# A change to a kernel

A Trainium2 kernel in raw Bass. Each change is traced through the code before it is run; then its result is given, and at the end why.

## The inputs

From the reference program:

~~~python
kernel_name = 'mk_decoder_postln_d1_seqx_r4_871be3'
~~~

The reference program's inputs, by name, type and shape:

~~~text
x: float32 [4, 1024, 256]
ctx_1024: float32 [4, 154, 256]
L0_attn_Wq: float32 [16, 256, 64]
L0_attn_Wk: float32 [16, 256, 64]
L0_attn_Wv: float32 [16, 256, 64]
L0_attn_Wp: float32 [1024, 256]
L0_attn_bp: float32 [256]
L0_xattn_conv_w: float32 [4, 256, 256]
L0_xattn_conv_b: float32 [256]
L0_ffn_Wg: float32 [256, 8]
L0_ffn_W1: float32 [8, 256, 1024]
L0_ffn_W2: float32 [8, 1024, 256]
~~~

## The kernel

This version passes the check below. Parts that the changes do not touch are left out, as marked.

~~~python
import concourse.bass as bass
from concourse import mybir
from contextlib import ExitStack
F32 = mybir.dt.float32
F32R = mybir.dt.float32r
ACT = mybir.ActivationFunctionType
ALU = mybir.AluOpType
AX = mybir.AxisListType
P = 128
BANK = 512
HILO = 2
QK_BITES = 4
V_BITES = 4
IT_BITES = 2 * QK_BITES + V_BITES
Q0, Q1, K0, K1 = range(QK_BITES)
BITE_SLOTS = ((1, 2, 3, 5), (1, 2, 3, 5, 6, 7, 9, 10))
def bites_to(pair, of_it):
    return IT_BITES * of_it + (QK_BITES if pair == 0 else IT_BITES)
def v_bites_to(of_it):
    return IT_BITES * of_it + QK_BITES + V_BITES
def wait(eng, sem, value):
    if isinstance(value, int) and value <= 0:
        return
    eng.wait_ge(sem, value)
def wait_then(eng, sem, value, passed):
    wait(eng, sem, value)
    if not isinstance(value, int):
        eng.sem_inc(passed, 1)
def build_constants(nc, ctx):
    ident = ctx.enter_context(nc.sbuf_tensor("ident", [P, P], F32))
    ident_zeroed = ctx.enter_context(nc.semaphore("ident_zeroed"))
# ... lines 32 to 38 stand in the diff
    HP = TILES
    CH = BANK // P
    PAIR_T = 2 * TILES
    IT_T = 2 * PAIR_T
    ITS = B * H // 4
    PER_BATCH = H // 4
    NT = ITS * IT_T
    PAIRS = 2 * ITS
    SCALE = E ** -0.5
    CHUNKS = NT // CH
    T_PAIRS = TILES // 2
    GROUPS = B * T_PAIRS
# ... lines 51 to 76 stand in the diff
        v_st = sb("v_st", [P, 3, HP, 2, HILO, E], F32R)
        probs = sb("probs", [P, 2, N])
        pT_hi = sb("pT_hi", [P, 2, HP, BANK], F32R)
        pT_lo = sb("pT_lo", [P, 2, HP, BANK], F32R)
        oT = sb("oT", [P, 2, BANK])
        o_sum = sb("o_sum", [P, CH, E])
# ... lines 83 to 86 left out
        scores = [ctx.enter_context(nc.psum_tensor(f"scores{i}", [P, N], F32)) for i in range(2)]
        pT_ps = [ctx.enter_context(nc.psum_tensor(f"pT_ps{i}", [P, CH, P], F32)) for i in range(2)]
        av_ps = ctx.enter_context(nc.psum_tensor("av_ps", [P, BANK], F32))
        misc_ps = ctx.enter_context(nc.psum_tensor("misc_ps", [P, BANK], F32))
# ... lines 91 to 116 left out
        qk_laid = sem("qk_laid")
# ... lines 118 to 129 left out
        o_stored = sem("o_stored")
        bite_ready = sem("bite_ready")
        bite_hi_done = sem("bite_hi_done")
        bite_lo_done = sem("bite_lo_done")
# ... lines 134 to 144 left out
        def exists(it, tt, ahead=0):
# ... lines 146 to 156 left out
        def _(sp):
# ... lines 158 to 170 left out
            def move_v(it):
                wait_then(sp, bite_lo_done, v_bites_to(it), const[3])
# ... lines 173 to 175 left out
            def load_xT(batch):
                sp.dma_start(xT[:, :, :, :].rearrange("p a k n -> p (a k n)").bitcast(F32),
                             xT_parts[bass.ds(batch, 1)].rearrange("b p a k n -> p (b a k n)")
                             ).then_inc(xT_loaded, 16)
# ... lines 180 to 190 stand in the diff
            def store_o(g, par, batch, head):
                wait_then(sp, o_done, 4 * (g + 1), const[3])
                sp.dma_start(o_dram[bass.ds(batch, 1), :, bass.ds(head * E, 2 * E)]
                             .rearrange("b (t p) n -> p (b t) n", p=P), o_out[:, par]).then_inc(o_stored, 16)
            def step(it, s):
# ... lines 196 to 202 left out
                if not (isinstance(it, int) and g == 0):
                    if s == 0:
                        prev = it - 1
# ... lines 206 to 212 left out
                if s == 0 and not final:
                    wait_then(sp, bite_ready, bites_to(1, it), const[3])
                    load_xT(nxt // PER_BATCH)
            def store_xT(b):
                sp.wait_ge(xT_low_done, T_PAIRS * (b + 1))
                for part in range(HILO):
                    sp.dma_start(xT_parts[b, :, part], xT_place(b)[part].bitcast(F32)).then_inc(xT_stored[b], 16)
            def load_x(b):
                wait(sp, x_transposed, T_PAIRS * (b - 1))
                sp.dma_start(x_tok[b % 2], x[b].rearrange("(t p) d -> p t d", p=P)).then_inc(x_in[b], 16)
            load_x(0)
            load_w(0, 0)
            load_wv(0, 0)
# ... lines 226 to 232 stand in the diff
            for b in range(B):
                sp.wait_ge(xT_stored[b], 16 * HILO)
            for s in range(2):
                step(0, s)
            with sp.Fori(1, ITS - 1) as it:
                for s in range(2):
# ... lines 239 to 244 stand in the diff
        def _(pool):
            def split_w(g, read):
                wait(pool, w_loaded, 4 * 16 * (g + 1))
                wait_then(pool, bite_ready, read, const[3])
                pool.tensor_copy(w_hi[:, :, :, :], w_raw[:, :, :, :]).then_inc(w_split_hi, 1)
                wait(pool, w_split_hi, g + 1)
                pool.tensor_tensor(w_lo[:, :, :, :], w_raw[:, :, :, :], w_hi[:, :, :, :].bitcast(F32),
                                   ALU.subtract).then_inc(w_split, 1)
            def split_wv(it):
                wait(pool, wv_loaded, 2 * 16 * (it + 1))
                wait_then(pool, bite_ready, v_bites_to(it - 1), const[3])
# ... lines 256 to 268 left out
            split_wv(0)
            split_w(1, bites_to(0, 0))
# ... lines 271 to 276 stand in the diff
                wait(pe, fold_read, folds)
                wait(pe, bite_lo_done, bites)
            def bite(g, k, of_it, bank):
                if k < QK_BITES:
# ... lines 281 to 283 left out
                    for n, (w, part) in enumerate(((w_hi, 0), (w_lo, 0), (w_hi, 1))):
                        for kc in range(KC):
                            last = pe.matmul(bank[:, :], w[:, i, kc, :], xT[:, part, kc, cols],
# ... lines 287 to 382 left out
        def _(act):
# ... lines 384 to 394 left out
            def exp(it, tt):
                T = it * IT_T + tt
                wait(act, max_ready, T + 1)
                wait(act, pT_ready, 2 * (T - 1))
                act.activation(probs[:, tt % 2, :], scores[tt % 2][:, :], ACT.Exp,
                               bias=neg_max[:, tt % 4:tt % 4 + 1],
                               accum_out=row_sum[:, tt % IT_T:tt % IT_T + 1]).then_inc(probs_ready, 1)
            def slot(it, tt):
                T = it * IT_T + tt
                pair, u = divmod(tt, PAIR_T)
                first = isinstance(it, int) and it == 0
# ... lines 406 to 408 left out
                if tt % CH == 0 and (not first or tt >= 2 * CH) and exists(it, tt, -2 * CH):
                    c = it * (IT_T // CH) + tt // CH - 2
# ... lines 411 to 416 stand in the diff
                    c = it * (IT_T // CH) + tt // CH
                    if tt % CH == 0:
                        wait(act, av_ready, c - 1)
                    for half in range(2):
                        wait(act, pT_ready, 2 * T + half + 1)
                        act.activation(pT_hi[:, (tt // CH) % 2, half * CH:(half + 1) * CH,
                                             (tt % CH) * P:(tt % CH + 1) * P],
                                       pT_ps[half][:, :, :], ACT.Copy).then_inc(pT_hi_done, 1)
# ... lines 425 to 435 left out
        def _(dve):
# ... lines 437 to 452 left out
            def slot(it, tt):
# ... lines 454 to 479 left out
                if exists(it, tt):
                    if first and tt in (0, CH):
                        dve.wait_ge(xT_stored[1 + tt // CH], 16 * HILO)
                    for half in range(2):
# ... lines 484 to 486 left out
                        dve.tensor_tensor(pT_lo[where], pT_ps[half][:, :, :], pT_hi[where].bitcast(F32),
                                          ALU.subtract).then_inc(pT_lo_done, 1)
            for kind, n in FIRST_WORK:
                if kind == "bite":
                    bite_lo(n, n, FIRST_BANKS[n % 2])
                else:
                    b, i = divmod(n, T_PAIRS)
                    cols = slice(i * 2 * P, (i + 1) * 2 * P)
                    dve.wait_ge(xT_high_done, n + 1)
                    dve.tensor_tensor(xT_place(b)[1][:, :, cols], xT_ps[n % 2],
                                      xT_place(b)[0][:, :, cols].bitcast(F32), ALU.subtract).then_inc(xT_low_done, 1)
# ... lines 498 to 504 stand in the diff
    S = ctx_in.shape[1]
    RATE = conv_w.shape[0]
    TILES = B * N // P
    TB = N // P
    HALF = N // 2
    TC = (S - RATE) // RATE + 1
    KC = D // P
    EX = Wg.shape[1]
    CAP = N // EX
    HT = HALF // P
    CT, CP = divmod(HALF - TC, P)
# ... lines 516 to 528 stand in the diff
            return ctx.enter_context(nc.sbuf_tensor(name, shape, dt))
        def psum(name, shape):
# ... lines 531 to 544 stand in the diff
        root = sb("root1", [P, 2])
        scale = sb("scale1", [P, 2])
        cw = sb("cw", [P, RATE, KC, D])
        wg = sb("wg", [P, KC, EX])
        old_T = sb("old_T", [P, RATE, KC, P])
# ... lines 550 to 554 left out
        before = sb("before", [P, P])
# ... lines 556 to 578 left out
        inside = sb("inside", [P, TB, EX])
        kept = sb("kept", [P, TB, EX])
# ... lines 581 to 598 stand in the diff
        oT_hi_done = sem("oT_hi_done")
        oT_lo_done = sem("oT_lo_done")
        y_ready = sem("y1_ready")
        z_done = sem("z1_done")
        stats_done = sem("stats1_done")
        moments_done = sem("moments1_done")
        root_done = sem("root1_done")
        scale_done = sem("scale1_done")
        x1_done = sem("x1_done")
        weights_in = sem("weights_in")
        moved = [sem(f"moved{b}") for b in range(B)]
# ... lines 610 to 612 left out
        old_placed = sem("old_placed")
        comp_ready = sem("comp_ready")
        sum_done = sem("sum_done")
        comp_added = sem("comp_added")
# ... lines 617 to 627 left out
        count_read = sem("count_read")
# ... lines 629 to 632 left out
        x1_b = x1[:, :, :].rearrange("p (b t) d -> p b t d", b=B)
        x2_b = x2[:, :, 0:D].rearrange("p (b t) d -> p b t d", b=B)
        MOVES = 4
        NEW = 3
        CONSTS = 8
        def stages(s):
# ... lines 639 to 659 stand in the diff
                sp.dma_start(x2_b[CP:P, b, CT, :], conv_b.rearrange("(a n) -> a n", a=1).broadcast_to([TC, D])
# ... lines 661 to 671 stand in the diff
                                         ((slice(0, P - SM), HT, TB - 1), (slice(SM, P), HT + 1)),
                                         ((slice(P - SM, P), HT, TB - 2), (slice(0, SM), HT + 2))):
# ... lines 674 to 688 stand in the diff
                pool.wait_ge(x_in[b], 16)
                pool.tensor_tensor(x1_b[:, b], x1_b[:, b], bias, ALU.add).then_inc(xb_done, 1)
                if b == 0:
                    pool.memset(old_T[:, :, :, :], 0.0).then_inc(old_cleared, 1)
# ... lines 693 to 698 left out
                    pool.memset(x2[:, :, GATE + 1:], 0.0).then_inc(consts_set, 1)
# ... lines 700 to 704 left out
                                       compare_op=ALU.is_gt, fill=0.0, base=0, pattern=[[1, EX], [-1, EX]],
                                       channel_multiplier=0).then_inc(consts_set, 1)
# ... lines 707 to 714 stand in the diff
                            out=xe_dram[:, :], out_offset=bass.IndirectOffsetOnAxis(ap=send_to[:, t:t + 1], axis=0),
                            in_=x2[:, t, :], in_offset=None).then_inc(sent, 16)
            pool.wait_ge(sent, 16 * TILES)
        @block.tensor
        def _(pe):
            def transposes(b, k):
                if k == OLD:
                    pe.wait_ge(x1_done, TB * b + HT + 2)
                    wait(pe, x2T_done, TB // 2 * b)
                    for kc in range(KC):
                        for t in range(2):
                            last = pe.transpose(old_ps[:, kc, t * P:(t + 1) * P],
                                                x1_b[:, b, HT + t, kc * P:(kc + 1) * P], ident[:, :])
                    last.then_inc(old_ready, 1)
# ... lines 729 to 738 stand in the diff
                if 0 <= i < TB // 2:
                    pe.wait_ge(x2_done, TB * b + 2 * i + 2)
                    wait(pe, x2T_done, TB // 2 * b + i)
                    for t in range(2):
                        for kc in range(KC):
                            last = pe.transpose(wide_ps[:, t, kc, :],
                                                x2_b[:, b, 2 * i + t, kc * P:(kc + 1) * P], ident[:, :])
                    last.then_inc(x2T_ready, 1)
            def products(b, k):
# ... lines 748 to 754 stand in the diff
                                             start=(kc == 0), stop=(kc == KC - 1))
                    last.then_inc(logits_ready, 1)
                if k == GATES:
# ... lines 758 to 763 left out
            for s in range(SLOTS):
                if s < TILES:
# ... lines 766 to 793 stand in the diff
                    act.wait_ge(moments2_done, TB * (b + 1))
                    act.activation(root2[:, :], moments2[:, :, 1], ACT.Sqrt, bias=eps[:, :]).then_inc(root2_done, 1)
                i = k - X2T
                if 0 <= i < TB // 2:
# ... lines 798 to 800 left out
                    act.activation(x2T[:, :, :, :], wide_ps[:, :, :, :], ACT.Copy).then_inc(x2T_done, 1)
                if k == GATES:
                    act.wait_ge(shifted, b + 1)
                    act.activation(gates[:, :, :], logits[:, :, :], ACT.Exp).then_inc(exp_done, 1)
# ... lines 805 to 817 stand in the diff
        def _(dve):
            steps = [0]
# ... lines 820 to 827 left out
            def place_old(b):
# ... lines 829 to 831 left out
                for kc in range(KC):
                    last = dve.tensor_copy(old_T[:, :, kc, CP:P],
# ... lines 834 to 847 stand in the diff
                    dve.bn_aggr(moments2[:, t, :], stats2[:, t, :]).then_inc(moments2_done, 1)
            def norm(b):
                dve.wait_ge(root2_done, b + 1)
                step(dve.reciprocal(scale2[:, :], root2[:, :]))
                for t in range(TB):
                    dve.tensor_scalar(x2_b[:, b, t, :], x2_b[:, b, t, :], moments2[:, t, 0:1],
                                      scale2[:, t:t + 1], ALU.subtract, ALU.mult).then_inc(x2_done, 1)
            def choose(b):
                dve.wait_ge(logits_ready, TB // 2 * (b + 1))
                step(dve.tensor_reduce(top[:, :], logits_ps, AX.X, ALU.max))
                dve.tensor_tensor(logits[:, :, :], logits_ps, spread(top), ALU.subtract).then_inc(shifted, 1)
# ... lines 859 to 875 left out
            def find_rows(b):
# ... lines 877 to 907 left out
                step(dve.tensor_tensor(row[:, :], row[:, :], place[:, :], ALU.add))
                dve.tensor_copy(send_to[:, tiles], row[:, :]).then_inc(rows_ready, 1)
            for s in range(SLOTS):
                for b, k in stages(s):
                    if k == PLACES:
# ... lines 913 to 926 stand in the diff
                        place_old(b)
                    elif k == NORM:
                        norm_stats(b)
                    elif k == NORM + 1:
# ... lines 931 to 949 stand in the diff
    ROWL = xe_dram.shape[1]
    ID, GATE = D, D + 1
    R = B * N // EX
    RT = R // P
    XE_RING = 3
    assert R == BANK
    ident = const[0]
    with ExitStack() as ctx:
        def sb(name, shape, dt=F32):
            return ctx.enter_context(nc.sbuf_tensor(name, shape, dt))
        def sem(name):
# ... lines 961 to 968 stand in the diff
        h = split_pair("h", [P, HC, R])
        y = sb("y", [P, 2, RT, D])
        eps = sb("eps3", [P, 1])
        stats = sb("stats3", [P, 2, RT, 6])
        moments = sb("moments3", [P, 2, RT, 2])
        root = sb("root3", [P, 2, RT])
        scale = sb("scale3", [P, 2, RT])
# ... lines 976 to 985 stand in the diff
        xeT_done = sem("xeT_done")
# ... lines 987 to 990 left out
        y_ready = sem("y_ready")
        z_done = sem("z3_done")
        sent = [sem(f"out_sent{i}") for i in range(2)]
        eps_set = sem("eps3_set")
        stats_done = sem("stats3_done")
        moments_done = sem("moments3_done")
        root_done = sem("root3_done")
        scale_done = sem("scale3_done")
# ... lines 999 to 1007 left out
        def _(sp):
            def load_xe(e):
                wait_sent(sp, e - XE_RING)
                sp.dma_start(xe[:, e % XE_RING], xe_dram[e * R:(e + 1) * R, :].rearrange("(t p) d -> p t d", p=P)
                             ).then_inc(xe_in[e % XE_RING], 16)
            load_xe(0)
# ... lines 1014 to 1036 stand in the diff
                    token = xe[:, e % XE_RING, t, ID:ID + 1].bitcast(mybir.dt.uint32)
# ... lines 1038 to 1046 stand in the diff
                    send(e - 1)
            send(EX - 1)
# ... lines 1049 to 1051 left out
        def _(pe):
            def transpose_rows(e):
                pe.wait_ge(xe_in[e % XE_RING], 16 * (e // XE_RING + 1))
                wait(pe, xeT_done, e)
                for k in range(KC):
                    for t in range(RT):
                        last = pe.transpose(xeT_ps[:, k, t * P:(t + 1) * P], xe[:, e % XE_RING, t, k * P:(k + 1) * P],
# ... lines 1059 to 1061 left out
            for e in range(EX):
# ... lines 1063 to 1074 left out
                pe.wait_ge(w2_split, e + 1)
                wait(pe, z_done, RT * e)
                for chunks in (range(LAST), range(LAST, HC)):
                    pe.wait_ge(h_done, HC * e + chunks[-1] + 1)
                    for t in range(RT):
                        for c in chunks:
                            for i, (a, b) in enumerate(products):
                                last = pe.matmul(y_ps[t][:, :], h[a][:, c, t * P:(t + 1) * P], w2[b][:, c, :],
                                                 start=(c == 0 and i == 0), stop=(c == LAST and i == 2))
                        if chunks[-1] == LAST:
                            last.then_inc(y_ready, 1)
# ... lines 1086 to 1098 stand in the diff
                act.activation(xeT[0][:, :, :], xeT_ps[:, :, :], ACT.Copy).then_inc(xeT_hi_done, 1)
            def take_root(e):
                act.wait_ge(eps_set, 1)
                act.wait_ge(moments_done, RT * (e + 1))
# ... lines 1103 to 1111 stand in the diff
                    act.wait_ge(h_ready, n + 1)
                    wait(act, h_done, n - 1)
# ... lines 1114 to 1123 left out
        def _(dve):
# ... lines 1125 to 1166 left out
def build(nc, x, ctx_in, Wq, Wk, Wv, Wp, bp, conv_w, conv_b, Wg, W1, W2, out):
    B, N, D = x.shape
    H, _, E = Wq.shape
    HID = W1.shape[2]
    TILES = B * N // P
    ROWL = D + 4
    xT_parts = nc.dram_tensor("xT_parts", [B, P, HILO, D // P, N], F32, kind="Internal").ap()
    o_dram = nc.dram_tensor("o_tokens", [B, N, H * E], F32, kind="Internal").ap()
# ... lines 1175 to 1188 stand in the diff
    import numpy as _np
    import concourse.bacc as _bacc
# ... lines 1191 to 1194 left out
    for name in _INS:
        a = _np.ascontiguousarray(inputs[name])
        arrays[f"in_{name}_dram"] = a
        args.append(nc.dram_tensor(f"in_{name}_dram", a.shape, _mybir.dt.from_np(a.dtype), kind="ExternalInput").ap())
    shape = inputs['x'].shape
    args.append(nc.dram_tensor("out_dram", shape, _mybir.dt.float32, kind="ExternalOutput").ap())
# ... lines 1201 to 1203 left out
~~~

## The check

Each version is built for the chip and then run in the instruction-level simulator with its race detector on. The run must end, and the outputs must be finite and agree with the reference within bounds. A version can fail by a data race, a semaphore race, a deadlock, NaN or inf, wrong values, a read of memory that it has not written, or a refusal by the build. The simulator fills memory that was never written with NaN and refuses most reads of bytes that still belong to an earlier tile.

## Change 1, to the kernel above

~~~diff
--- before.py
+++ after.py
@@ -32,7 +32,7 @@
     ident_ready = ctx.enter_context(nc.semaphore("ident_ready"))
     passed = ctx.enter_context(nc.semaphore("passed"))
     return ident, ident_zeroed, ident_ready, passed
-def build_attention(nc, x, xT_parts, Wq, Wk, Wv, o_dram, const):
+def build_attention(nc, x, xT_parts, Wq, Wk, Wv, o_dram, const, xT, qk_hi, qk_lo, early):
     B, _, _, KC, N = xT_parts.shape
     H, D, E = Wq.shape
     TILES = N // P
@@ -51,26 +51,23 @@
     ASM = 12
     assert 2 * E == P and HP == 8 and SCALE == 0.125
     ident, ident_zeroed, ident_ready, _ = const
-    FIRST_WORK = [("x^T", g) for g in range(T_PAIRS)]
-    for k in range(QK_BITES + V_BITES):
-        FIRST_WORK.append(("bite", k))
-        done = T_PAIRS + (GROUPS - T_PAIRS) * max(0, k - 1) // (QK_BITES + V_BITES - 2)
-        upto = T_PAIRS + (GROUPS - T_PAIRS) * k // (QK_BITES + V_BITES - 2)
-        FIRST_WORK += [("x^T", g) for g in range(done, min(upto, GROUPS)) if k > 0]
+    FIRST_WORK = [("x^T", g) for g in range(T_PAIRS)] + [("bite", k) for k in range(QK_BITES)]
+    rest = iter(range(T_PAIRS, GROUPS))
+    FIRST_WORK += [("x^T", next(rest)) for _ in range(T_PAIRS)]
+    for k in range(V_BITES):
+        FIRST_WORK.append(("bite", QK_BITES + k))
+        FIRST_WORK += [("x^T", next(rest)) for _ in range((GROUPS - 2 * T_PAIRS) // V_BITES)]
     with ExitStack() as ctx:
         def sb(name, shape, dt=F32):
             return ctx.enter_context(nc.sbuf_tensor(name, shape, dt))
         def sem(name):
             return ctx.enter_context(nc.semaphore(name))
-        xT = sb("xT", [P, HILO, KC, N], F32R)
         w_raw = sb("w_raw", [P, 2, KC, 2 * E])
         w_hi = sb("w_hi", [P, 2, KC, 2 * E], F32R)
         w_lo = sb("w_lo", [P, 2, KC, 2 * E], F32R)
         wv_raw = sb("wv_raw", [P, KC, 4 * E])
         wv_hi = sb("wv_hi", [P, KC, 4 * E], F32R)
         wv_lo = sb("wv_lo", [P, KC, 4 * E], F32R)
-        qk_hi = sb("qk_hi", [P, 2, N], F32R)
-        qk_lo = sb("qk_lo", [P, 2, N], F32R)
         q_st = sb("q_st", [P, 2, 2, N], F32R)
         k_hh = sb("k_hh", [P, 2, 2, N], F32R)
         k_ll = sb("k_ll", [P, 2, 2, N], F32R)
@@ -180,11 +177,17 @@
             def lay_out(g, par, bites):
                 wait_then(sp, bite_lo_done, bites, const[3])
                 wait(sp, scores_ready, PAIR_T * (g - 1))
+                lay_out_q(par)
+                lay_out_k(par)
+            lo, hi = slice(0, E), slice(E, P)
+            def lay_out_q(par):
                 for h in range(2):
                     rows = slice(h * E, (h + 1) * E)
-                    lo, hi = slice(0, E), slice(E, P)
                     for dst, src in ((q_st[lo, par, h], qk_hi[rows, 0]), (q_st[hi, par, h], qk_lo[rows, 0])):
                         sp.dma_start(dst.bitcast(F32), src.bitcast(F32)).then_inc(qk_laid, 16)
+            def lay_out_k(par):
+                for h in range(2):
+                    rows = slice(h * E, (h + 1) * E)
                     for buf, src in ((k_hh, qk_hi[rows, 1]), (k_ll, qk_lo[rows, 1])):
                         for half in (lo, hi):
                             sp.dma_start(buf[half, par, h].bitcast(F32), src.bitcast(F32)).then_inc(qk_laid, 16)
@@ -226,7 +229,10 @@
             load_x(1)
             load_w(1, 2)
             load_x(2)
-            lay_out(0, 0, bites_to(0, 0))
+            sp.wait_ge(bite_lo_done, K0)
+            lay_out_q(0)
+            sp.wait_ge(bite_lo_done, QK_BITES)
+            lay_out_k(0)
             load_x(3)
             for b in (1, 2, 3, 0):
                 store_xT(b)
@@ -239,6 +245,11 @@
                     step(it, s)
             for s in range(2):
                 step(ITS - 1, s)
+            sp.wait_ge(qk_laid, 16 * ASM * PAIRS)
+            early.load_wp(sp)
+            sp.wait_ge(o_stored, 16 * (PAIRS - 1))
+            early.load_o(sp, 0)
+            early.load_o(sp, 1)
             store_o(PAIRS - 1, 1, B - 1, H - 2)
             sp.wait_ge(o_stored, 16 * PAIRS)
         @block.gpsimd
@@ -271,6 +282,7 @@
             step(0)
             with pool.Fori(1, ITS - 1) as it:
                 step(it)
+            early.split_wp_low(pool)
         @block.tensor
         def _(pe):
             def misc_free(folds, bites):
@@ -411,6 +423,9 @@
                     wait(act, av_ready, c + 1)
                     wait(act, fold_ready, c - 1)
                     act.activation(oT[:, (tt // CH) % 2, :], av_ps[:, :], ACT.Copy).then_inc(oT_done, 1)
+                if isinstance(it, int) and it == ITS - 1 and tt == IT_T - CH:
+                    act.wait_ge(bite_ready, bites_to(1, it))
+                    early.split_wp_high(act)
                 if exists(it, tt, 1):
                     exp(it, tt + 1)
                 if exists(it, tt):
@@ -498,7 +513,56 @@
             maximum(0, 0)
             maximum(0, 1)
             run(dve, slot)
-def build_project_route(nc, o_dram, x, Wp, bp, ctx_in, conv_w, conv_b, Wg, x2, xe_dram, weights, const):
+class ForProjection:
+    RING = 3
+    TILES = 2
+    def __init__(self, nc, ctx, xT, qk_hi, qk_lo, o_dram, Wp):
+        HE, D = Wp.shape
+        CC = HE // P
+        self.o_rows = o_dram.rearrange("b n c -> (b n) c")
+        self.wp_rows = Wp.rearrange("(e c h) n -> h e c n", h=2, c=CC)
+        flat = [xT[:, part].rearrange("p k n -> p (k n)") for part in range(HILO)]
+        self.wp_hi, self.wp_lo = [f.rearrange("p (c d) -> p c d", c=CC) for f in flat]
+        self.wp_raw = (qk_hi[:, :, :].rearrange("p a n -> p (a n)").bitcast(F32)
+                       .rearrange("p (c d) -> p c d", c=CC))
+        self.o_tok = [qk_lo[:, i].bitcast(F32) for i in range(self.TILES)]
+        self.wp_in = ctx.enter_context(nc.semaphore("wp_in"))
+        self.wp_hi_done = ctx.enter_context(nc.semaphore("wp_hi_done"))
+        self.wp_split = ctx.enter_context(nc.semaphore("wp_split"))
+        self.o_in = [ctx.enter_context(nc.semaphore(f"o_in{i}")) for i in range(self.RING)]
+    def load_wp(self, sp):
+        for h in range(2):
+            sp.dma_start(self.wp_raw[h * (P // 2):(h + 1) * (P // 2), :, :], self.wp_rows[h]).then_inc(self.wp_in, 16)
+    def load_o(self, sp, s):
+        sp.dma_start(self.o_tok[s % self.RING], self.o_rows[s * P:(s + 1) * P, :]).then_inc(self.o_in[s % self.RING], 16)
+    def split_wp_high(self, act):
+        act.wait_ge(self.wp_in, 32)
+        act.activation(self.wp_hi, self.wp_raw, ACT.Copy).then_inc(self.wp_hi_done, 1)
+    def split_wp_low(self, pool):
+        pool.wait_ge(self.wp_hi_done, 1)
+        pool.tensor_tensor(self.wp_lo, self.wp_raw, self.wp_hi.bitcast(F32), ALU.subtract).then_inc(self.wp_split, 1)
+class ExpertWeights:
+    def __init__(self, nc, ctx, W1, W2):
+        _, D, HID = W1.shape
+        self.W1, self.W2 = W1, W2
+        shapes = ([P, D // P, HID], [P, HID // P, D])
+        self.raw = [ctx.enter_context(nc.sbuf_tensor(f"w{i + 1}_raw", s, F32)) for i, s in enumerate(shapes)]
+        self.high = [ctx.enter_context(nc.sbuf_tensor(f"w{i + 1}_hi", s, F32R)) for i, s in enumerate(shapes)]
+        self.low = [ctx.enter_context(nc.sbuf_tensor(f"w{i + 1}_lo", s, F32R)) for i, s in enumerate(shapes)]
+        self.loaded = [ctx.enter_context(nc.semaphore(f"w{i + 1}_in")) for i in range(2)]
+        self.high_done = [ctx.enter_context(nc.semaphore(f"w{i + 1}_hi_done")) for i in range(2)]
+        self.split = [ctx.enter_context(nc.semaphore(f"w{i + 1}_split")) for i in range(2)]
+    def load(self, sp, i, e):
+        W = (self.W1, self.W2)[i]
+        sp.dma_start(self.raw[i][:, :, :], W[e].rearrange("(k p) n -> p k n", p=P)).then_inc(self.loaded[i], 16)
+    def split_high(self, act, i, e):
+        act.wait_ge(self.loaded[i], 16 * (e + 1))
+        act.activation(self.high[i][:, :, :], self.raw[i][:, :, :], ACT.Copy).then_inc(self.high_done[i], 1)
+    def split_low(self, pool, i, e):
+        pool.wait_ge(self.high_done[i], e + 1)
+        pool.tensor_tensor(self.low[i][:, :, :], self.raw[i][:, :, :], self.high[i][:, :, :].bitcast(F32),
+                           ALU.subtract).then_inc(self.split[i], 1)
+def build_project_route(nc, o_dram, x, bp, ctx_in, conv_w, conv_b, Wg, x2, xe_dram, early, weights, const):
     B, N, D = x.shape
     HE = o_dram.shape[2]
     CC = HE // P
@@ -516,13 +580,13 @@
     MT, MP = divmod(N - S, P)
     SC = S - P * (TB - 1 - MT)
     SM = S % P
-    RING = 3
-    STAGES = 12
+    RING = early.RING
+    LAG = 2
+    STAGES = 14
     SLOTS = TILES + STAGES
-    OLD, COMP, NORM, X2T, GATES, PLACES = 1, 2, 3, 5, 9, 10
+    MOVE, OLD, COMP, NORM, X2T, GATES, PLACES = 3, 4, 5, 5, 8, 12, 13
     assert CT == HT - 1 and MT == TB - 2 and CP + TC == P and SC + MP == P and S == P + SM and MP + SM == P
     ident, _, _, _ = const
-    w1_raw, w2_raw, expert_w_in, W1, W2 = weights
     ID, GATE = D, D + 1
     with ExitStack() as ctx:
         def sb(name, shape, dt=F32):
@@ -531,14 +595,12 @@
             return ctx.enter_context(nc.psum_tensor(name, shape, F32))
         def sem(name):
             return ctx.enter_context(nc.semaphore(name))
-        wp_raw = sb("wp_raw", [P, CC, D])
-        wp_hi = sb("wp_hi", [P, CC, D], F32R)
-        wp_lo = sb("wp_lo", [P, CC, D], F32R)
+        wp_hi, wp_lo, wp_split, o_in = early.wp_hi, early.wp_lo, early.wp_split, early.o_in
         bp_all = sb("bp_all", [P, D])
         eps = sb("eps", [P, 1])
-        o_tok = sb("o_tok", [P, RING, HE])
-        oT_hi = sb("oT_hi", [P, 2, CC, P], F32R)
-        oT_lo = sb("oT_lo", [P, 2, CC, P], F32R)
+        o_tok = early.o_tok + [sb("o_tok", [P, HE])[:, :]]
+        oT_hi = sb("oT_hi", [P, LAG + 1, CC, P], F32R)
+        oT_lo = sb("oT_lo", [P, LAG + 1, CC, P], F32R)
         x1 = sb("x1", [P, TILES, D])
         stats = sb("stats1", [P, 2, 6])
         moments = sb("moments1", [P, 2, 2])
@@ -581,18 +643,16 @@
         row = sb("row", [P, TB])
         send_to = sb("send_to", [P, TILES], mybir.dt.uint32)
         oT_ps = [psum(f"oT_ps{i}", [P, CC, P]) for i in range(2)]
-        y_ps = [psum(f"y1_ps{i}", [P, D]) for i in range(2)]
+        y_banks = [psum(f"y1_ps{i}", [P, BANK]) for i in range(2)]
+        y_ps = [bank[:, 0:D] for bank in y_banks]
+        comp_ps = y_banks[0][:, D:2 * D]
         wide_ps = psum("wide_ps", [P, 2, KC, P])
         thin_ps = psum("thin_ps", [P, BANK])
         old_ps = wide_ps[:, :, :, :].rearrange("p a k n -> p (a k n)").rearrange("p (k n) -> p k n", k=KC)
         logits_ps = thin_ps[:, 0:TB * EX].rearrange("p (t e) -> p t e", t=TB)
         total_ps = thin_ps[:, TB * EX:(TB + 1) * EX]
-        wp_in = sem("wp_in")
         bp_in = sem("bp_in")
         consts_set = sem("consts_set")
-        wp_hi_done = sem("wp_hi_done")
-        wp_split = sem("wp_split")
-        o_in = [sem(f"o_in{i}") for i in range(RING)]
         x_in = [sem(f"x1_x_in{b}") for b in range(B)]
         xb_done = sem("xb_done")
         oT_ready = sem("oT_ready")
@@ -639,21 +699,15 @@
             return [(b, s - TB * (b + 1)) for b in range(B) if 0 <= s - TB * (b + 1) < STAGES]
         @block.sync
         def _(sp):
-            o_rows = o_dram.rearrange("b n c -> (b n) c")
             def load_o(s):
                 wait(sp, oT_ready, s - RING + 1)
-                sp.dma_start(o_tok[:, s % RING, :], o_rows[s * P:(s + 1) * P, :]).then_inc(o_in[s % RING], 16)
-            load_o(0)
-            load_o(1)
-            wp_rows = Wp.rearrange("(e c h) n -> h e c n", h=2, c=CC)
-            for h in range(2):
-                sp.dma_start(wp_raw[h * (P // 2):(h + 1) * (P // 2), :, :], wp_rows[h]).then_inc(wp_in, 16)
+                sp.dma_start(o_tok[s % RING], early.o_rows[s * P:(s + 1) * P, :]).then_inc(o_in[s % RING], 16)
+            load_o(2)
             for b in range(B):
                 sp.dma_start(x1_b[:, b], x[b].rearrange("(t p) d -> p t d", p=P)).then_inc(x_in[b], 16)
                 if b == 0:
                     sp.dma_start(bp_all[:, :], bp.rearrange("(a n) -> a n", a=1).broadcast_to([P, D])
                                  ).then_inc(bp_in, 16)
-                    load_o(2)
             sp.dma_start(cw[:, :, :, :], conv_w.rearrange("r (k p) d -> p r k d", p=P)).then_inc(weights_in, 16)
             sp.dma_start(wg[:, :, :], Wg.rearrange("(k p) e -> p k e", p=P)).then_inc(weights_in, 16)
             for b in range(B):
@@ -661,11 +715,13 @@
                              ).then_inc(new_in[b], 16)
                 sp.dma_start(x2_b[MP:P, b, MT, :], ctx_in[b, 0:SC, :]).then_inc(new_in[b], 16)
                 sp.dma_start(x2_b[:, b, TB - 1, :], ctx_in[b, SC:S, :]).then_inc(new_in[b], 16)
+            for i in range(2):
+                weights.load(sp, i, 0)
             for s in range(SLOTS):
                 if s + RING < TILES:
                     load_o(s + RING)
                 for b, k in stages(s):
-                    if k == COMP:
+                    if k == MOVE:
                         sp.wait_ge(x1_done, TB * (b + 1))
                         for dst, src in (((slice(0, P - TC), 0, HT), (slice(TC, P), 0)),
                                          ((slice(P - TC, P), 0, HT - 1), (slice(0, TC), 1)),
@@ -674,15 +730,10 @@
                             n = dst[2] - dst[1]
                             sp.dma_start(x2_b[dst[0], b, dst[1]:dst[2], :], x1_b[src[0], b, src[1]:src[1] + n, :]
                                          ).then_inc(moved[b], 16)
-            sp.dma_start(w1_raw[:, :, :], W1[0].rearrange("(k p) h -> p k h", p=P)).then_inc(expert_w_in[0], 16)
-            sp.dma_start(w2_raw[:, :, :], W2[0].rearrange("(c p) d -> p c d", p=P)).then_inc(expert_w_in[1], 16)
         @block.gpsimd
         def _(pool):
             pool.memset(eps[:, :], 1e-5).then_inc(consts_set, 1)
             pool.memset(ones[:, :], 1.0).then_inc(consts_set, 1)
-            pool.wait_ge(wp_hi_done, 1)
-            pool.tensor_tensor(wp_lo[:, :, :], wp_raw[:, :, :], wp_hi[:, :, :].bitcast(F32),
-                               ALU.subtract).then_inc(wp_split, 1)
             pool.wait_ge(bp_in, 16)
             bias = bp_all[:, :].rearrange("p (a d) -> p a d", a=1).broadcast_to([P, TB, D])
             for b in range(B):
@@ -707,8 +758,13 @@
             for b in range(B):
                 pool.wait_ge(new_in[b], 16 * NEW)
                 pool.wait_ge(moved[b], 16 * MOVES)
-                pool.tensor_tensor(x2_b[:, b], x2_b[:, b], x1_b[:, b], ALU.add).then_inc(sum_done, 1)
+                for t in range(0, TB, 2):
+                    pool.tensor_tensor(x2_b[:, b, t:t + 2], x2_b[:, b, t:t + 2], x1_b[:, b, t:t + 2], ALU.add
+                                       ).then_inc(sum_done, 1)
                 for c in ([b - 1] if b > 0 else []) + ([b] if b == B - 1 else []):
+                    if c == B - 1:
+                        for i in range(2):
+                            weights.split_low(pool, i, 0)
                     pool.wait_ge(rows_ready, c + 1)
                     for t in range(c * TB, (c + 1) * TB):
                         pool.indirect_dma_start(
@@ -729,10 +785,10 @@
                 if k == COMP:
                     pe.wait_ge(weights_in, 32)
                     pe.wait_ge(old_placed, b + 1)
-                    wait(pe, count_read, b)
+                    wait(pe, comp_added, b)
                     for r in range(RATE):
                         for kc in range(KC):
-                            last = pe.matmul(thin_ps[:, 0:D], old_T[:, r, kc, :], cw[:, r, kc, :],
+                            last = pe.matmul(comp_ps, old_T[:, r, kc, :], cw[:, r, kc, :],
                                              start=(r == 0 and kc == 0), stop=(r == RATE - 1 and kc == KC - 1))
                     last.then_inc(comp_ready, 1)
                 i = k - X2T
@@ -748,7 +804,7 @@
                 i = k - X2T
                 if 0 <= i < TB // 2:
                     pe.wait_ge(x2T_done, TB // 2 * b + i + 1)
-                    pe.wait_ge(comp_added, b + 1)
+                    wait(pe, count_read, b)
                     for t in range(2):
                         for kc in range(KC):
                             last = pe.matmul(logits_ps[:, 2 * i + t, :], x2T[:, t, kc, :], wg[:, kc, :],
@@ -766,28 +822,27 @@
                     pe.wait_ge(o_in[s % RING], 16 * (s // RING + 1))
                     wait(pe, oT_lo_done, s - 1)
                     for c in range(CC):
-                        last = pe.transpose(oT_ps[s % 2][:, c, :], o_tok[:, s % RING, c * P:(c + 1) * P],
+                        last = pe.transpose(oT_ps[s % 2][:, c, :], o_tok[s % RING][:, c * P:(c + 1) * P],
                                             ident[:, :])
                     last.then_inc(oT_ready, 1)
                 for b, k in stages(s):
                     transposes(b, k)
-                if 1 <= s <= TILES:
-                    if s == 1:
+                tile = s - LAG
+                if 0 <= tile < TILES:
+                    if tile == 0:
                         pe.wait_ge(wp_split, 1)
-                    par = (s - 1) % 2
-                    pe.wait_ge(oT_lo_done, s)
-                    wait(pe, z_done, s - 2)
+                    ring = tile % (LAG + 1)
+                    pe.wait_ge(oT_lo_done, tile + 1)
+                    wait(pe, z_done, tile - 1)
                     for n, (a, w) in enumerate(((oT_hi, wp_hi), (oT_hi, wp_lo), (oT_lo, wp_hi))):
                         for c in range(CC):
-                            last = pe.matmul(y_ps[par][:, :], a[:, par, c, :], w[:, c, :],
+                            last = pe.matmul(y_ps[tile % 2], a[:, ring, c, :], w[:, c, :],
                                              start=(n == 0 and c == 0), stop=(n == 2 and c == CC - 1))
                     last.then_inc(y_ready, 1)
                 for b, k in stages(s):
                     products(b, k)
         @block.scalar
         def _(act):
-            act.wait_ge(wp_in, 32)
-            act.activation(wp_hi[:, :, :], wp_raw[:, :, :], ACT.Copy).then_inc(wp_hi_done, 1)
             act.wait_ge(consts_set, 1)
             def stage(b, k):
                 if k == NORM:
@@ -805,13 +860,17 @@
             for s in range(SLOTS):
                 if s < TILES:
                     act.wait_ge(oT_ready, s + 1)
-                    wait(act, y_ready, s - 1)
-                    act.activation(oT_hi[:, s % 2], oT_ps[s % 2][:, :, :], ACT.Copy).then_inc(oT_hi_done, 1)
+                    wait(act, y_ready, s - LAG)
+                    act.activation(oT_hi[:, s % (LAG + 1)], oT_ps[s % 2][:, :, :], ACT.Copy).then_inc(oT_hi_done, 1)
                 for b, k in stages(s):
                     stage(b, k)
-                if 1 <= s <= TILES:
-                    par = (s - 1) % 2
-                    act.wait_ge(moments_done, s)
+                if s == TILES + LAG:
+                    for i in range(2):
+                        weights.split_high(act, i, 0)
+                tile = s - LAG
+                if 0 <= tile < TILES:
+                    par = tile % 2
+                    act.wait_ge(moments_done, tile + 1)
                     act.activation(root[:, par:par + 1], moments[:, par, 1:2], ACT.Sqrt,
                                    bias=eps[:, :]).then_inc(root_done, 1)
         @block.vector
@@ -834,14 +893,16 @@
                                            old_ps[:, kc, 0:TC * RATE].rearrange("p (t r) -> p r t", r=RATE))
                 last.then_inc(old_placed, 1)
             def norm_stats(b):
-                dve.wait_ge(sum_done, b + 1)
+                dve.wait_ge(sum_done, TB // 2 * b + CT // 2 + 1)
                 dve.wait_ge(comp_ready, b + 1)
-                dve.tensor_tensor(x2_b[:, b, CT, :], thin_ps[:, 0:D], x2_b[:, b, CT, :], ALU.add
+                dve.tensor_tensor(x2_b[:, b, CT, :], comp_ps, x2_b[:, b, CT, :], ALU.add
                                   ).then_inc(comp_added, 1)
                 wait(dve, x2_done, TB * b)
                 for t in [t for t in range(TB) if t != CT] + [CT]:
                     if t == CT:
                         dve.wait_ge(comp_added, b + 1)
+                    else:
+                        dve.wait_ge(sum_done, TB // 2 * b + t // 2 + 1)
                     dve.bn_stats(stats2[:, t, :], x2_b[:, b, t, :]).then_inc(stats2_done, 1)
                 dve.wait_ge(stats2_done, TB * (b + 1))
                 for t in range(TB):
@@ -913,14 +974,16 @@
                         find_rows(b)
                 if s < TILES:
                     dve.wait_ge(oT_hi_done, s + 1)
-                    dve.tensor_tensor(oT_lo[:, s % 2], oT_ps[s % 2][:, :, :], oT_hi[:, s % 2].bitcast(F32),
+                    ring = s % (LAG + 1)
+                    dve.tensor_tensor(oT_lo[:, ring], oT_ps[s % 2][:, :, :], oT_hi[:, ring].bitcast(F32),
                                       ALU.subtract).then_inc(oT_lo_done, 1)
-                if 2 <= s < TILES + 2:
-                    par = s % 2
-                    dve.wait_ge(root_done, s - 1)
+                tile = s - LAG - 1
+                if 0 <= tile < TILES:
+                    par = tile % 2
+                    dve.wait_ge(root_done, tile + 1)
                     dve.reciprocal(scale[:, par:par + 1], root[:, par:par + 1]).then_inc(scale_done, 1)
-                    dve.wait_ge(scale_done, s - 1)
-                    dve.tensor_scalar(x1[:, s - 2, :], x1[:, s - 2, :], moments[:, par, 0:1],
+                    dve.wait_ge(scale_done, tile + 1)
+                    dve.tensor_scalar(x1[:, tile, :], x1[:, tile, :], moments[:, par, 0:1],
                                       scale[:, par:par + 1], ALU.subtract, ALU.mult).then_inc(x1_done, 1)
                 for b, k in stages(s):
                     if k == OLD:
@@ -931,19 +994,19 @@
                         norm(b)
                     elif k == GATES:
                         choose(b)
-                if 1 <= s <= TILES:
-                    prev = s - 1
-                    par = prev % 2
-                    dve.wait_ge(y_ready, s)
-                    dve.wait_ge(xb_done, prev // TB + 1)
-                    dve.tensor_tensor(x1[:, prev, :], y_ps[par][:, :], x1[:, prev, :], ALU.add).then_inc(z_done, 1)
-                    dve.wait_ge(z_done, s)
-                    dve.bn_stats(stats[:, par, :], x1[:, prev, :]).then_inc(stats_done, 1)
-                    dve.wait_ge(stats_done, s)
-                    wait(dve, x1_done, s - 2)
+                tile = s - LAG
+                if 0 <= tile < TILES:
+                    par = tile % 2
+                    dve.wait_ge(y_ready, tile + 1)
+                    dve.wait_ge(xb_done, tile // TB + 1)
+                    dve.tensor_tensor(x1[:, tile, :], y_ps[par], x1[:, tile, :], ALU.add).then_inc(z_done, 1)
+                    dve.wait_ge(z_done, tile + 1)
+                    dve.bn_stats(stats[:, par, :], x1[:, tile, :]).then_inc(stats_done, 1)
+                    dve.wait_ge(stats_done, tile + 1)
+                    wait(dve, x1_done, tile - 1)
                     dve.bn_aggr(moments[:, par, :], stats[:, par, :]).then_inc(moments_done, 1)
-def build_experts(nc, W1, W2, w1_raw, w2_raw, w_in, xe_dram, out, const):
-    EX, D, HID = W1.shape
+def build_experts(nc, weights, xe_dram, out, const):
+    EX, D, HID = weights.W1.shape
     B, N, _ = out.shape
     KC = D // P
     HC = HID // P
@@ -961,8 +1024,8 @@
             return ctx.enter_context(nc.semaphore(name))
         def split_pair(name, shape):
             return sb(name + "_hi", shape, F32R), sb(name + "_lo", shape, F32R)
-        w1 = split_pair("w1", [P, KC, HID])
-        w2 = split_pair("w2", [P, HC, D])
+        w1, w2 = zip(weights.high, weights.low)
+        w1_split, w2_split = weights.split
         xe = sb("xe", [P, XE_RING, RT, ROWL])
         xeT = split_pair("xeT", [P, KC, R])
         h_act = sb("h_act", [P, 2, R])
@@ -976,10 +1039,6 @@
         xeT_ps = ctx.enter_context(nc.psum_tensor("xeT_ps", [P, KC, R], F32))
         h_ps = [ctx.enter_context(nc.psum_tensor(f"h_ps{i}", [P, R], F32)) for i in range(2)]
         y_ps = [ctx.enter_context(nc.psum_tensor(f"y_ps{i}", [P, D], F32)) for i in range(RT)]
-        w1_hi_done = sem("w1_hi_done")
-        w1_split = sem("w1_split")
-        w2_hi_done = sem("w2_hi_done")
-        w2_split = sem("w2_split")
         xe_in = [sem(f"xe_in{i}") for i in range(XE_RING)]
         xeT_ready = sem("xeT_ready")
         xeT_hi_done = sem("xeT_hi_done")
@@ -1014,23 +1073,19 @@
             load_xe(1)
             for e in range(1, EX):
                 sp.wait_ge(w1_split, e)
-                sp.dma_start(w1_raw[:, :, :], W1[e].rearrange("(k p) h -> p k h", p=P)).then_inc(w_in[0], 16)
+                weights.load(sp, 0, e)
                 sp.wait_ge(w2_split, e)
-                sp.dma_start(w2_raw[:, :, :], W2[e].rearrange("(c p) d -> p c d", p=P)).then_inc(w_in[1], 16)
+                weights.load(sp, 1, e)
                 if e + 1 < EX:
                     load_xe(e + 1)
         @block.gpsimd
         def _(pool):
             def split_w1(e):
-                pool.wait_ge(w1_hi_done, e + 1)
                 wait(pool, h_ready, HC * e)
-                pool.tensor_tensor(w1[1][:, :, :], w1_raw[:, :, :], w1[0][:, :, :].bitcast(F32),
-                                   ALU.subtract).then_inc(w1_split, 1)
+                weights.split_low(pool, 0, e)
             def split_w2(e):
-                pool.wait_ge(w2_hi_done, e + 1)
                 wait(pool, y_ready, RT * e)
-                pool.tensor_tensor(w2[1][:, :, :], w2_raw[:, :, :], w2[0][:, :, :].bitcast(F32),
-                                   ALU.subtract).then_inc(w2_split, 1)
+                weights.split_low(pool, 1, e)
             def send(e):
                 for t in range(RT):
                     pool.wait_ge(out_done, RT * e + t + 1)
@@ -1038,9 +1093,8 @@
                     pool.indirect_dma_start(out=out_rows, out_offset=bass.IndirectOffsetOnAxis(ap=token, axis=0),
                                             in_=y[:, e % 2, t, :], in_offset=None).then_inc(sent[e % 2], 16)
             for e in range(EX):
-                if e == 0:
-                    split_w1(0)
-                split_w2(e)
+                if e > 0:
+                    split_w2(e)
                 if e + 1 < EX:
                     split_w1(e + 1)
                 if e > 0:
@@ -1086,13 +1140,11 @@
         @block.scalar
         def _(act):
             def split_w1(e):
-                act.wait_ge(w_in[0], 16 * (e + 1))
                 wait(act, h_ready, HC * e)
-                act.activation(w1[0][:, :, :], w1_raw[:, :, :], ACT.Copy).then_inc(w1_hi_done, 1)
+                weights.split_high(act, 0, e)
             def split_w2(e):
-                act.wait_ge(w_in[1], 16 * (e + 1))
                 wait(act, y_ready, RT * e)
-                act.activation(w2[0][:, :, :], w2_raw[:, :, :], ACT.Copy).then_inc(w2_hi_done, 1)
+                weights.split_high(act, 1, e)
             def rows_high(e):
                 act.wait_ge(xeT_ready, e + 1)
                 wait(act, h_ready, HC * e)
@@ -1103,9 +1155,7 @@
                 wait(act, scale_done, e - 1)
                 act.activation(root[:, e % 2, :], moments[:, e % 2, :, 1], ACT.Sqrt, bias=eps[:, :]
                                ).then_inc(root_done, 1)
-            split_w1(0)
             rows_high(0)
-            split_w2(0)
             for e in range(EX):
                 for c in range(HC):
                     n = e * HC + c
@@ -1175,14 +1225,15 @@
     xe_dram = nc.dram_tensor("expert_rows", [B * N, ROWL], F32, kind="Internal").ap()
     with ExitStack() as ctx:
         const = build_constants(nc, ctx)
-        build_attention(nc, x, xT_parts, Wq, Wk, Wv, o_dram, const)
-        x2 = ctx.enter_context(nc.sbuf_tensor("x2", [P, TILES, ROWL], F32))
-        w1_raw = ctx.enter_context(nc.sbuf_tensor("w1_raw", [P, D // P, HID], F32))
-        w2_raw = ctx.enter_context(nc.sbuf_tensor("w2_raw", [P, HID // P, D], F32))
-        w_in = [ctx.enter_context(nc.semaphore(f"expert_w{i}_in")) for i in (1, 2)]
-        build_project_route(nc, o_dram, x, Wp, bp, ctx_in, conv_w, conv_b, Wg, x2, xe_dram,
-                            (w1_raw, w2_raw, w_in, W1, W2), const)
-        build_experts(nc, W1, W2, w1_raw, w2_raw, w_in, xe_dram, out, const)
+        xT = ctx.enter_context(nc.sbuf_tensor("xT", [P, HILO, D // P, N], F32R))
+        qk_hi = ctx.enter_context(nc.sbuf_tensor("qk_hi", [P, 2, N], F32R))
+        qk_lo = ctx.enter_context(nc.sbuf_tensor("qk_lo", [P, 2, N], F32R))
+        early = ForProjection(nc, ctx, xT, qk_hi, qk_lo, o_dram, Wp)
+        build_attention(nc, x, xT_parts, Wq, Wk, Wv, o_dram, const, xT, qk_hi, qk_lo, early)
+        weights = ExpertWeights(nc, ctx, W1, W2)
+        with nc.sbuf_tensor("x2", [P, TILES, ROWL], F32) as x2:
+            build_project_route(nc, o_dram, x, bp, ctx_in, conv_w, conv_b, Wg, x2, xe_dram, early, weights, const)
+        build_experts(nc, weights, xe_dram, out, const)
 _INS = ['x', 'ctx_1024', 'L0_attn_Wq', 'L0_attn_Wk', 'L0_attn_Wv', 'L0_attn_Wp', 'L0_attn_bp',
         'L0_xattn_conv_w', 'L0_xattn_conv_b', 'L0_ffn_Wg', 'L0_ffn_W1', 'L0_ffn_W2']
 def kernel(**inputs):
~~~

### Trace

1. Hunks in order.
- `FIRST_WORK` is reordered. `xT`, `qk_hi`, `qk_lo` move to the outer stack.
- `lay_out` splits into `lay_out_q` and `lay_out_k`. The first layout waits `bite_lo_done` 2, then 4.
- SP ends attention with `early.load_wp` and two `early.load_o`. Pool and ACT split Wp inside attention.
- `ForProjection` aliases Wp halves on `xT`, `wp_raw` on `qk_hi`, and two `o_tok` slots on `qk_lo`.
- `ExpertWeights` holds raw, high and low weights.
- Route: `LAG` 2, `STAGES` 14, new stage numbers, `oT_hi/lo` rings of 3, and `comp_ps` moved from `thin_ps` to `y_banks[0][:, D:2 * D]`.
- `sum_done` now counts four per batch; the weights split at slot 34.
- Experts drop their own first split, and `x2` is freed before them.

2. Shapes. HP = 8 gives N = 1024, and B = 4. `comp_ps` needs 2D within 512, which D = 256 of the input shapes meets, and KC = 2. One part of `xT` is 2048 floats and CC*D must match, so CC = 8 and HE = 1024. Hence `qk_lo[:, i]` (1024 floats) holds one token row, and `qk_hi` (2048) holds Wp. ITS = 16, PAIRS = 32, TILES = 32, TB = 8, EX = 8.

3. `FIRST_WORK`: groups 0-3, bites 0-3, groups 4-7, then four times a bite and (16-8)//4 = 2 groups. That is 16 groups and 8 bites, with `rest` used up exactly. Could SP and PE block each other? `load_x(3)` waits `x_transposed` 8. Groups 4-7 need batch 1 only, which is loaded earlier. The K layout wait needs bites 0-3, which need batch 0 only. No cycle appears in the printed lines; the bank waits of this phase are left out.

4. First layout. Bites Q0, Q1 are numbers 0 and 1, so `sp.wait_ge(bite_lo_done, K0)` with K0 = 2 covers both Q halves, and 4 covers K. DMAs: 4 for q and 8 for k, which is ASM = 12.

5. Early Wp load into `qk_hi`. Its last readers are the layout DMAs. `sp.wait_ge(qk_laid, 16 * ASM * PAIRS)` is the full count of all 32 layouts, so no partial completion can meet it. The same wait frees `qk_lo` for the o loads.

6. Early o loads read o_dram rows 0-255, which are batch 0. By then 31 stores are issued, and `sp.wait_ge(o_stored, 16 * (PAIRS - 1))` is their full count. The 32nd store is issued after and writes batch 3. Closed.

7. ACT writes `xT` part 0 at it = 15, tt = 28. The last reader is PE bite 191: 8 first bites, 12 for each of 15 iterations, then 4, which is 192. `act.wait_ge(bite_ready, bites_to(1, it))` waits 12*15+12 = 192. Pool writes part 1 only after `wp_hi_done`, which follows it. Does ACT hang on `wp_in`? SP reaches the load after its store of pair 30, needing `o_done` 124, whose last chunk is 123. ACT copies that chunk at tt = 20, before its stop at 28. The DVE slot that finishes it is left out, but nothing printed makes it need ACT beyond slot 28.

8. Space in route, in KiB: early 32, weights 48 if HID is 1024, x2 32.5, x1 32, oT 24, cw about 8, old_T 4, o_tok 4, the rest a few. This is about 190 against roughly 208.

9. Projection rings. Tile s writes ring s%3 after `y_ready` s-2, so tile s-3 is consumed. `oT_ps[s%2]` waits `oT_lo_done` s-1. `y_ps[tile%2]` waits `z_done` tile-1, so tile-2 was read. `load_o(s)` waits `oT_ready` s-2. First trip s = 2: tile 0 waits `wp_split`. Last: tile 31 at s = 33, normalised at s = 34. All hold.

10. Stages. MOVE at slot 8b+11 needs `x1_done` 8b+8, met in DVE slot 8b+10. OLD at 8b+12 needs `x2T_done` 4b, met by slot 8b+11. X2T runs at 8b+16 to 8b+19 with `count_read` b from slot 8b+13. `SLOTS` = 46 reaches PLACES of batch 3 at slot 45. `sum_done`: CT = 3 waits 4b+2, and tile 7 waits 4b+4. Pool sums batch b before the sends of b-1. No hang.

11. Bank of `comp_ps`. It shares a 2 KiB bank with the even tiles' `y_ps[0]`. Does `start` of one harm the other? Both groups run whole on PE, one after the other, and data is not cleared, so the sums survive.

12. Is PE's COMP ordered against DVE's read of `y_ps[0]`? Take b = 0. PE slot 12 runs tile 10 into bank 0 and increments `y_ready`. DVE slot 12 does `place_old(0)` first, incrementing `old_placed`, and only afterwards `dve.tensor_tensor(x1[:, tile, :], y_ps[par], ...)` for tile 10. PE slot 13 transposes tile 13 behind `oT_lo_done` 12, a DVE slot 11 event. It then does COMP behind `weights_in`, `old_placed` 1 and `wait(pe, comp_added, 0)`, which is no wait. None of these follows `z_done` 11. PE may write bank 0 while DVE reads it, in the same quadrants, on disjoint columns.

13. The other direction. DVE slot 13 reads `comp_ps` in `norm_stats(0)` after `sum_done` 2. PE slot 14 writes tile 12 into bank 0 behind `oT_lo_done` 13 (slot 12) and `z_done` 11 (tile 10, end of DVE slot 12). Neither follows `comp_added` 1, whose first PE wait is COMP of batch 1 at slot 21. So nothing orders the two; if Pool's sum is late, DVE reads while PE writes. The Trainium skill's PSUM page says a TensorE write and a VectorE read in one bank and quadrant at once collide, disjoint columns included. Batches 1 and 2 repeat this.

14. Experts. `zip(weights.high, weights.low)` gives w1 and w2 as pairs. Split 0 is done in route (ACT slot 34, Pool before the last sends), and PE waits `w1_split`, `w2_split` e+1. The SP reload waits `split` e, which follows both readers of `raw`. Fine.

15. Weighing. Aliases, counts and rings close. What stays open is the bank shared by `comp_ps` and `y_ps[0]`, with no order between PE and DVE in both directions. On ordinary timing PE has 8 transposes before COMP, so the overlap is possible rather than certain, and a check of overlapping bytes alone would not see it. The forecast is a PSUM bank conflict reported as a data race, with passing the main alternative.

Verdict before the run: it fails with a data race (chance of passing: 42 in 100).

### Result

The version failed with a data race.

~~~text
PsumBankConflict: PSUM bank conflict (core 0): PE WRITE(y1_ps0) and the earlier DVE READ(y1_ps0) both use PSUM bank 4, partitions 0-31, and nothing orders them: the earlier instruction is DVE instruction #2194 and engine PE is only synchronized with DVE instructions through #2193.
Prior Instruction I-7860 : DVE TensorTensor wait:S[xb_done]>=2 out=[dt.float32@x1_set+2560:[[8192, 128], [1, 256]]] in=[dt.float32@y1_ps0_set:[[512, 128], [1, 256]], dt.float32@x1_set+2560:[[8192, 128], [1, 256]]] op=AluOpType.add  update:S[z1_done]++1
Current Instruction I-6489 :  PE Matmult wait:S[old_placed]>=1 out=[dt.float32@y1_ps0_set+256:[[512, 128], [1, 256]]] in=[dt.float32@cw_set:[[2048, 128], [1, 256]], dt.float32@old_T_set:[[1024, 128], [1, 128]]] start_tensor_calc=True stop_tensor_calc=False tile_size=(128, 128) tile_position=(0, 0) 
~~~

## Trying a fix

Step 12 found it: PE's COMP product, gated by `old_placed` 1, conflicts in bank 4 with the DVE tile 10 add (`xb_done` 2, `x1_set+2560`). Moving `comp_ps` back to `thin_ps`, with its former waits, orders both neighbours and also closes step 13's direction.

~~~diff
--- before.py
+++ after.py
@@ -646,7 +646,7 @@
         y_banks = [psum(f"y1_ps{i}", [P, BANK]) for i in range(2)]
         y_ps = [bank[:, 0:D] for bank in y_banks]
-        comp_ps = y_banks[0][:, D:2 * D]
         wide_ps = psum("wide_ps", [P, 2, KC, P])
         thin_ps = psum("thin_ps", [P, BANK])
+        comp_ps = thin_ps[:, 0:D]
         old_ps = wide_ps[:, :, :, :].rearrange("p a k n -> p (a k n)").rearrange("p (k n) -> p k n", k=KC)
         logits_ps = thin_ps[:, 0:TB * EX].rearrange("p (t e) -> p t e", t=TB)
@@ -786,5 +786,5 @@
                     pe.wait_ge(weights_in, 32)
                     pe.wait_ge(old_placed, b + 1)
-                    wait(pe, comp_added, b)
+                    wait(pe, count_read, b)
                     for r in range(RATE):
                         for kc in range(KC):
@@ -805,5 +805,5 @@
                 if 0 <= i < TB // 2:
                     pe.wait_ge(x2T_done, TB // 2 * b + i + 1)
-                    wait(pe, count_read, b)
+                    pe.wait_ge(comp_added, b + 1)
                     for t in range(2):
                         for kc in range(KC):
~~~

COMP now waits until batch b-1 is read out of `thin_ps`, and logits wait for `comp_added` b + 1; both lie in `thin_ps`, and neither touches the `y_ps[0]` bank. The risk is a deadlock: COMP of b and PLACES of b-1 share slot 8b+13, but DVE runs `find_rows` first in that slot, before `norm_stats`, and the slots coincided before the change too. The bank count stays the same. A second fault hidden behind the first remains possible. Chance of passing: 85 in 100.

The patched version passed the check.

COMP leaves the `y_ps[0]` bank by its new place; the two restored waits order its use of `thin_ps`. The pass confirms that the checker finds no unordered access in either bank and that the shared slot 8b+13 does not deadlock; the patched version was not run on a chip. It is a cure. It gives up one part of the change, the separate place for COMP's output, so COMP of b must again follow `count_read` b, where the change asked this only of the logits. That `find_rows` raises `count_read` rests on left-out lines, which the forecast did not say.

## Why change 1 failed

The deciding rule is that PSUM accesses of two engines need an order by bank and quadrant, even on disjoint columns; the message applies it and the PSUM page agrees. Before the change, COMP lay in `thin_ps` between the `count_read` and `comp_added` waits, and the `y_ps` tiles had `z_done`.

A chip would be harmed whenever the accesses overlap: the PSUM page measures error 1004 and wrong read data. How often they would was not run.

The trace in hindsight. The verdict was right. Step 12 decided it, and its pair is the one reported. The result settles its "may write bank 0" for the checker: unordered is enough. Step 13's reverse pair, tile 12's matmul against the `comp_ps` read, was not reported, but the code bears it out; in the patched version `comp_ps` has left that bank and the logits wait for `comp_added`. The sizes inferred in step 2 agree with the message: 8192 = 32 x 256. Steps 3 and 7 rested partly on left-out lines (the first-phase bank waits and the DVE slot), and step 8 on a guessed HID; the patched version, which keeps those parts, built and ran.

To carry over. When a change moves a matmul output into spare columns of a PSUM bank already in use, check that PE's waits follow every other engine's earlier accesses to that bank in the same quadrants, at whatever columns, and that the next writer there waits for the new reader. A semaphore incremented earlier in the same slot does not cover a later read.
